# Splitting the KV high and low buffers into per-chunk tensors, with a new SBUF layout and chunked XK evacuation

A Trainium2 kernel in raw Bass, reviewed for correctness before it was run.

## The reference

~~~python
import numpy as np
import jax
import jax.numpy as jnp
def _softmax(x, axis=-1):
    return jax.nn.softmax(x, axis=axis)
def _gelu(x):
    return jax.nn.gelu(x, approximate=True)
def _silu(x):
    return jax.nn.silu(x)
def _sigmoid(x):
    return jax.nn.sigmoid(x)
def _layernorm(x, axis=-1, eps=1e-05):
    m = jnp.mean(x, axis=axis, keepdims=True)
    v = jnp.var(x, axis=axis, keepdims=True)
    return (x - m) / jnp.sqrt(v + eps)
def _scatter_add(tgt, idx, src, axis=0):
    return tgt.at[idx].add(src)
def _segment_sum(src, seg, n):
    return jax.ops.segment_sum(src, seg, n)
kernel_name = 'mk_recurrent_d1_jaxref_r4_306570'
def setup_inputs(seed: int=0):
    np.random.seed(seed)
    _w = jnp.asarray
    def _L0_attn_setup():
        import jax, jax.numpy as jnp
        import numpy as np
        D_MODEL = 256
        D_FF = 1024
        FFN_H = int(2 * D_FF / 3)
        B, S = (4, 1024)
        LN_EPS = 1e-05
        ATTN_EPS = 1e-06
        def layer_norm(x, g, b):
            mu = jnp.mean(x, axis=-1, keepdims=True)
            var = jnp.mean(jnp.square(x - mu), axis=-1, keepdims=True)
            return (x - mu) * jax.lax.rsqrt(var + LN_EPS) * g + b
        key = jax.random.key(seed)
        ks = jax.random.split(key, 16)
        s = 0.02
        return {'x': jax.random.normal(ks[0], (B, S, D_MODEL), dtype=jnp.float32), 'Wqkv': jax.random.normal(ks[1], (D_MODEL, 3 * D_MODEL), dtype=jnp.float32) * s, 'bqkv': jnp.zeros((3 * D_MODEL,), jnp.float32), 'Wg': jax.random.normal(ks[2], (D_MODEL, FFN_H), dtype=jnp.float32) * s, 'bg': jnp.zeros((FFN_H,), jnp.float32), 'Wu': jax.random.normal(ks[3], (D_MODEL, FFN_H), dtype=jnp.float32) * s, 'bu': jnp.zeros((FFN_H,), jnp.float32), 'Wd': jax.random.normal(ks[4], (FFN_H, D_MODEL), dtype=jnp.float32) * s, 'bd': jnp.zeros((D_MODEL,), jnp.float32), 'g1': jnp.ones((D_MODEL,), jnp.float32), 'b1': jnp.zeros((D_MODEL,), jnp.float32), 'g2': jnp.ones((D_MODEL,), jnp.float32), 'b2': jnp.zeros((D_MODEL,), jnp.float32)}
    _L0_attn_in = _L0_attn_setup()
    def _L0_ffn_setup():
        import jax, jax.numpy as jnp
        import numpy as np
        EPS = 1e-05
        @jax.custom_vjp
        def ste_quantize(w):
            scale = jnp.maximum(jnp.mean(jnp.abs(w)), EPS)
            return jnp.clip(jnp.round(w / scale), -1.0, 1.0)
        def _ste_fwd(w):
            return (ste_quantize(w), None)
        def _ste_bwd(_, g):
            return (g,)
        ste_quantize.defvjp(_ste_fwd, _ste_bwd)
        key = jax.random.key(seed)
        k1, k2 = jax.random.split(key)
        x = jax.random.normal(k1, (8, 2048, 256), dtype=jnp.float32)
        weight = jax.random.normal(k2, (256, 256), dtype=jnp.float32) * 0.02
        return {'x': x, 'weight': weight}
    _L0_ffn_in = _L0_ffn_setup()
    _d = {'L0_attn_x': _L0_attn_in['x'], 'L0_attn_Wqkv': _L0_attn_in['Wqkv'], 'L0_attn_bqkv': _L0_attn_in['bqkv'], 'L0_attn_Wg': _L0_attn_in['Wg'], 'L0_attn_bg': _L0_attn_in['bg'], 'L0_attn_Wu': _L0_attn_in['Wu'], 'L0_attn_bu': _L0_attn_in['bu'], 'L0_attn_Wd': _L0_attn_in['Wd'], 'L0_attn_bd': _L0_attn_in['bd'], 'L0_attn_g1': _L0_attn_in['g1'], 'L0_attn_b1': _L0_attn_in['b1'], 'L0_attn_g2': _L0_attn_in['g2'], 'L0_attn_b2': _L0_attn_in['b2'], 'L0_ffn_weight': _L0_ffn_in['weight']}
    _x0 = _d['L0_attn_x']
    _d['L0_attn_x'] = jax.random.normal(jax.random.fold_in(jax.random.key(seed), 1), (8, 2048, 256), dtype=_x0.dtype)
    del _x0
    return _d
def reference(L0_attn_x, L0_attn_Wqkv, L0_attn_bqkv, L0_attn_Wg, L0_attn_bg, L0_attn_Wu, L0_attn_bu, L0_attn_Wd, L0_attn_bd, L0_attn_g1, L0_attn_b1, L0_attn_g2, L0_attn_b2, L0_ffn_weight):
    def _L0_attn_ref(x, Wqkv, bqkv, Wg, bg, Wu, bu, Wd, bd, g1, b1, g2, b2):
        import jax, jax.numpy as jnp
        import numpy as np
        D_MODEL = 256
        D_FF = 1024
        FFN_H = int(2 * D_FF / 3)
        B, S = (4, 1024)
        LN_EPS = 1e-05
        ATTN_EPS = 1e-06
        def layer_norm(x, g, b):
            mu = jnp.mean(x, axis=-1, keepdims=True)
            var = jnp.mean(jnp.square(x - mu), axis=-1, keepdims=True)
            return (x - mu) * jax.lax.rsqrt(var + LN_EPS) * g + b
        qkv = jnp.einsum('bsd,de->bse', x, Wqkv) + bqkv
        q, k, v = jnp.split(qkv, 3, axis=-1)
        qp = jax.nn.elu(q) + 1.0
        kp = jax.nn.elu(k) + 1.0
        kv = jnp.einsum('bsd,bse->bde', kp, v)
        num = jnp.einsum('bsd,bde->bse', qp, kv)
        k_sum = jnp.sum(kp, axis=1)
        den = jnp.einsum('bsd,bd->bs', qp, k_sum)[..., None]
        attn = num / (den + ATTN_EPS)
        x = layer_norm(x + attn, g1, b1)
        gate = jnp.einsum('bsd,dh->bsh', x, Wg) + bg
        up = jnp.einsum('bsd,dh->bsh', x, Wu) + bu
        ffn = jnp.einsum('bsh,hd->bsd', jax.nn.silu(gate) * up, Wd) + bd
        return layer_norm(x + ffn, g2, b2)
    def _L0_ffn_ref(x, weight):
        import jax, jax.numpy as jnp
        import numpy as np
        EPS = 1e-05
        @jax.custom_vjp
        def ste_quantize(w):
            scale = jnp.maximum(jnp.mean(jnp.abs(w)), EPS)
            return jnp.clip(jnp.round(w / scale), -1.0, 1.0)
        def _ste_fwd(w):
            return (ste_quantize(w), None)
        def _ste_bwd(_, g):
            return (g,)
        ste_quantize.defvjp(_ste_fwd, _ste_bwd)
        w_ternary = ste_quantize(weight)
        scale = jnp.maximum(jnp.mean(jnp.abs(weight)), EPS)
        return jnp.einsum('bsi,oi->bso', x, w_ternary * scale)
    x = L0_attn_x
    xn = _layernorm(x, axis=-1)
    s = _L0_attn_ref(xn, L0_attn_Wqkv, L0_attn_bqkv, L0_attn_Wg, L0_attn_bg, L0_attn_Wu, L0_attn_bu, L0_attn_Wd, L0_attn_bd, L0_attn_g1, L0_attn_b1, L0_attn_g2, L0_attn_b2)
    g = _silu(_L0_ffn_ref(xn, L0_ffn_weight))
    x = x + s * g
    return x
_drawn_inputs = setup_inputs
def setup_inputs(seed=0):
    import zlib
    import numpy as np
    out = dict(_drawn_inputs(seed))
    spreads = {'L0_attn_bqkv': (0.0, 0.714),
     'L0_attn_bg': (0.0, 2.0),
     'L0_attn_bu': (0.0, 2.0),
     'L0_attn_bd': (0.0, 2.0),
     'L0_attn_g1': (1.0, 0.6),
     'L0_attn_b1': (0.0, 0.8),
     'L0_attn_g2': (1.0, 0.6),
     'L0_attn_b2': (0.0, 0.681)}
    factors = {'L0_attn_Wqkv': 53.608, 'L0_attn_Wg': 8.0, 'L0_attn_Wu': 8.0, 'L0_attn_Wd': 8.0}
    for name, (base, spread) in spreads.items():
        noise = np.random.default_rng([zlib.crc32(name.encode()), seed]).standard_normal(out[name].shape)
        drawn = base * np.exp(spread * noise) if base else spread * noise
        out[name] = jnp.asarray(drawn.astype(out[name].dtype))
    for name, factor in factors.items():
        out[name] = (out[name] * factor).astype(out[name].dtype)
    return out
~~~

## The kernel before

This version passed the check below.

Parts that the change does not touch are left out, as marked.

~~~python
from contextlib import ExitStack
import concourse.bass as bass
from concourse import mybir
P = 128
D = 256
DC = D // P
H = 682
HF = H // P
HT = H - HF * P
HC = HF + 1
UT = 64
MAIN = 32
REM = HT - MAIN
TH = MAIN + 3 * REM
BIAS = UT + TH
BATCH, SEQ = 8, 2048
TOK = 512
TILES = TOK // P
PAIRS = TILES // 2
GROUPS = BATCH * SEQ // TOK
GPB = SEQ // TOK
LEAD = GPB + 1
PLAIN = GPB
KVW = D + 2
SHIFT = 8
LN_EPS = 1e-5
ATTN_EPS = 1e-6
SCALE_EPS = 1e-5
RING = 5
HRING = 3
KP = 2
KU = 1
SG = 3
RZ = 3
LN0 = LEAD + 1
FIRST_WARM = 3
WARM_PRODUCTS = 3
FIRST_PRODUCTS = 8
FIRST_OUT = 2
XT = LEAD
TURNED = LEAD
ZT0 = 1
ZT1 = GROUPS - 1
BLOCK = 32
# ... lines 45 to 48 left out
LATE_D = 4
TENSOR_JOBS = steps("""
    K 0, D 4, KV 0, KV 1, D 5, K 1, N 0, N 1, N 2, N 3, G 0, U 0, G 1, U 1, G 2, B 0, U 2, Q 0, Q 1,
    B 1, G 3, D 0, D 1, U 3, G 4, XK 0, U 4, XK 1, XK 2, XK 3, GU 5, D 2, TZ 0, TZ 1, D 3""")
SCALAR_STEPS = steps("""
# ... lines 54 to 58 left out
VECTOR_STEPS = steps("""
# ... lines 60 to 64 left out
GPSIMD_STEPS = steps("""
# ... lines 66 to 69 left out
END_JOBS = steps("""
    D 4, D 5, G 0, U 0, G 1, U 1, G 2, D 0, U 2, G 3, D 1, U 3, G 4, D 2, U 4, GU 5, D 3""")
END_SCALAR = steps("""
# ... lines 73 to 75 left out
END_VECTOR = steps("""
    zT_low 0, zT_low 1, ffn_rows 0, h_rows 0, ffn_rows 1, h_low 0, last_stats 0, h_rows 1, h_low 1,
    last_shift 0, h_rows 2, h_low 2, h_rows 3, h_rows 4, h_low 3, h_low 4, h_rows 5, h_low 5""")
END_GPSIMD = steps("""
# ... lines 80 to 82 left out
DRAIN_VECTOR = steps("""
    ffn_rows 0, ffn_rows 1, last_stats 0, end_rows 0""")
FILL_JOBS = fill("""
# ... lines 86 to 91 left out
FILL_SCALAR = fill("""
# ... lines 93 to 102 left out
FILL_VECTOR = fill("""
# ... lines 104 to 114 left out
FILL_GPSIMD = fill("""
# ... lines 116 to 134 left out
def schedule(i):
# ... lines 136 to 139 left out
    for kind, n in order_of(i, FILL_JOBS, TENSOR_JOBS, END_JOBS):
        g = {"K": a, "Q": q + 1, "XK": a, "TX": a + 1, "G": f, "U": f, "GU": f, "D": f - 1 if n >= LATE_D else f}.get(kind, q)
        if kind == "TZ" and ZT0 <= g < ZT1:
            continue
        if 0 <= g < GROUPS and (kind != "KV" or q % GPB == 0) and (kind, g, n) not in FILL_JOBS:
            jobs.append((kind, g, n))
    return jobs
VECTORS = 7
HIDDEN_VECTORS = 8
GU_LOADS = 10
D_LOADS = 11
ITERATIONS = range(-1, GROUPS + 1)
SETUP_JOBS = ("setup_bias_0", "setup_bias_1", "setup_bias_2", "setup_sum", "setup_transposes")
OWN_BANK = ("D", "XK")
JOBS = [j for i in ITERATIONS for j in schedule(i) if j[0] not in OWN_BANK + SETUP_JOBS]
WARMS = [j for j in JOBS if j[0] == "warm"]
FILLED = FILL_JOBS + FILL_SCALAR + FILL_VECTOR + FILL_GPSIMD
NUMBER = {j: n for n, j in enumerate(JOBS)}
def build_kernel(nc, x, wqkv, bqkv, wg, bg, wu, bu, wd, bd, g1, b1, g2, b2, wt, out):
    f32, f32r = mybir.dt.float32, mybir.dt.float32r
    ALU, ACT = mybir.AluOpType, mybir.ActivationFunctionType
    x_v = x.rearrange("b s d -> (b s) d").rearrange("(g t p) d -> g p t d", t=TILES, p=P)
    out_v = out.rearrange("b s d -> (b s) d").rearrange("(g t p) d -> g p t d", t=TILES, p=P)
    def row(v):
        return v.rearrange("(a n) -> a n", a=1)
    ctx = ExitStack()
    with ctx:
        def sb(name, shape, dt=f32):
            return ctx.enter_context(nc.sbuf_tensor(name, shape, dt))
        def sem(name):
            return ctx.enter_context(nc.semaphore(name))
        NGU = (2 * HF + 1) * P
        hb = sb("hb", [P, 2 * HC])
        rstd0 = sb("rstd0", [P, LN0, TILES])
        wk_h = sb("wk_h", [P, DC, D], f32r)
        wk_l = sb("wk_l", [P, DC, D], f32r)
        tern = sb("tern", [P, DC, D], f32r)
        kp_h = sb("kp_h", [P, TILES, D], f32r)
        kp_l = sb("kp_l", [P, TILES, D], f32r)
        wd_h = sb("wd_h", [P, HC, D], f32r)
        wd_l = sb("wd_l", [P, HF, D], f32r)
        hb0 = sb("hb0", [P, 2 * HC])
        wq_h = sb("wq_h", [P, DC, D], f32r)
        wq_l = sb("wq_l", [P, DC, D], f32r)
        xT_h = sb("xT_h", [P, XT, DC, TOK], f32r)
        xT_l = sb("xT_l", [P, XT, DC, TOK], f32r)
        h_h = sb("h_h", [P, HRING, TOK], f32r)
        h_l = sb("h_l", [P, HRING, TOK], f32r)
        ht = sb("ht", [P, TOK], f32r)
        zT_h = sb("zT_h", [P, DC, TOK], f32r)
        zT_l = sb("zT_l", [P, DC, TOK], f32r)
        xn_h = sb("xn_h", [P, TILES, D], f32r)
        xn_l = sb("xn_l", [P, TILES, D], f32r)
        wgu_h = sb("wgu_h", [P, DC, NGU], f32r)
        wgu_l = sb("wgu_l", [P, DC, NGU], f32r)
        qp_h = sb("qp_h", [P, DC, TOK + SHIFT], f32r)
        consts = sb("consts", [P, 4])
        nmr0 = sb("nmr0", [P, LN0, TILES])
        kv_h = sb("kv_h", [P, DC, D + SHIFT], f32r)
        qp_l = sb("qp_l", [P, DC, TOK + SHIFT], f32r)
        masks = sb("masks", [P, 2])
        mv = sb("mv", [P, 3, TILES, 2])
        kv_l = sb("kv_l", [P, DC, D + SHIFT], f32r)
        norm1 = sb("norm1", [P, 2, TILES])
        norm2 = sb("norm2", [P, 2, TILES])
        den = sb("den", [P, 2, 2])
        hb1 = sb("hb1", [P, 2 * HC])
        ve = sb("ve", [P, 3, TILES])
        vecs = sb("vecs", [P, 5, DC])
        tscale = sb("tscale", [P, 4])
        st = sb("st", [P, 3, TILES, 6])
        ident = sb("ident", [P, P])
        wv_h = sb("wv_h", [P, DC, D], f32r)
        wv_l = sb("wv_l", [P, DC, D], f32r)
        bvb = sb("bvb", [P, D])
        bk1b = sb("bk1b", [P, D])
        g1b = sb("g1b", [P, D])
        g2b = sb("g2b", [P, D])
        b2b = sb("b2b", [P, D])
        xa = sb("xa", [P, 2, TILES, D])
        xn = sb("xn", [P, TILES, D])
        kp = sb("kp", [P, KP, 2, D])
        ku = sb("ku", [P, KU, 2, D])
        ksum = sb("ksum", [P, 2, D])
        xq = sb("xq", [P, 3, TILES, D])
        qp = sb("qp", [P, DC, TOK])
        rz = sb("rz", [P, RZ, TILES, D])
        sg = sb("sg", [P, SG, TILES, D])
        hs = sb("hs", [P, 2, TOK])
        ones, one_zero, neg_half = consts[:, 0:1], consts[:, 1:3], consts[:, 3:4]
        bq, bq1, nbq, g1c, b1c = (vecs[:, n, :] for n in range(5))
        less_h, less_w = masks[:, 0:1], masks[:, 1:2]
        rstd1, nmr1 = norm1[:, 0, :], norm1[:, 1, :]
        rstd2, nmr2 = norm2[:, 0, :], norm2[:, 1, :]
        bank = [ctx.enter_context(nc.psum_tensor(f"bank{n}", [P, 512], f32)) for n in range(RING)]
        xk_bank = ctx.enter_context(nc.psum_tensor("xk_bank", [P, 512], f32))
        d_bank = [ctx.enter_context(nc.psum_tensor(f"d_bank{n}", [P, 512], f32)) for n in range(2)]
        s_w = {n: sem("s_load_" + n) for n in ("k", "q", "t", "bk", "gu", "d", "v")}
        s_clear = sem("s_clear")
        s_mask = sem("s_mask")
        s_vec = sem("s_vec")
        s_hvec = sem("s_hvec")
        s_x0 = [sem(f"s_x0_{p}") for p in range(PAIRS)]
        s_b1w = sem("s_b1w")
        s_hb1 = sem("s_hb1")
        s_xa = [sem(f"s_xa{n}") for n in range(2)]
        s_xq = [sem(f"s_xq{n}") for n in range(3)]
        s_out = [sem(f"s_out{n}") for n in range(RZ)]
# ... lines 248 to 253 left out
        names = ("warm first_act first_warm w_bq1 w_bk w_qkh w_qkl w_abs w_sum w_scale w_half "
                 "w_vh w_vl w_neg w_tern w_ternT w_tern_r w_b1w w_row w_hb w_guh w_gul w_db w_dh w_dl w_dt "
                 "bn0 ag0 ve0 rs0 xn nm0 xh xl tn tz TX xTh xTl K k1 mK eK kp kph kpl ks XK xk xkl KV kv kvh kvl "
                 "Q mQ eQ qp qph qpl N d1 d2 xr r bn1 ag1 ve1 rs1 nm1 z TZ zTh zTl zg B sg "
                 "G GU S h hh hl ha D r2 bn2 ag2 ve2 rs2 nm2 n2 a b c o bs gs xb a_last o_last").split()
        S = {n: sem("s_" + n) for n in names}
        def parts3(hi_l, lo_l, hi_r, lo_r):
            return ((hi_l, hi_r), (lo_l, hi_r), (hi_l, lo_r))
        def job_bank(kind, g, n):
            return bank[NUMBER[kind, g, n] % RING]
        def hidden(g, c):
            return job_bank("U", g, c) if c < HF else hs[:, (HC * g + c) % 2, :]
        def normed(g):
            return xq[:, 0, :, :] if g < PLAIN and g % 2 else xn[:, :, :]
# ... lines 268 to 273 left out
            return g if g < ZT0 else g - ZT1 + ZT0
        def turns(g):
            return len(range(TURNED + (g - TURNED) % 2, g + 1, 2))
        def freed(kind, g, n):
            return {
                "TX": ("xTl", PAIRS * g + n + 1), "K": ("k1", PAIRS * g + n + 1),
                "Q": ("qp", DC * g + n + 1), "KV": ("kvl", DC * (g // GPB) + n + 1),
                "N": ("r", TILES * g + n + 1), "TZ": ("zTl", PAIRS * g + n + 1),
                "B": ("sg", PAIRS * g + n + 1), "G": ("S", HC * g + n + 1),
                "warm": ("warm", WARMS.index((kind, g, n)) + 1 if kind == "warm" else 0),
                "U": ("hl", HC * g + n + 1), "GU": ("h", HC * g + n + 1),
            }[kind]
        bias_line = xq[:, 1:3, :, :].rearrange("p a t d -> p (a t d)")[0:1, 0:NGU]
        b1w = nc.dram_tensor("b1w", (NGU,), f32, kind="Internal").ap()
        turned = nc.dram_tensor("turned", (2, D, TOK), f32, kind="Internal").ap()
        z_turned = nc.dram_tensor("z_turned", (2, D, TOK), f32, kind="Internal").ap()
        ROW_PARTS = [slice(at, min(at + 512, NGU)) for at in range(0, NGU, 512)]
        block = ctx.enter_context(nc.Block())
        xk_h, xk_l = kv_h[:, :, 0:D], kv_l[:, :, 0:D]
        raw_v = xq[:, 1:3, :, :].rearrange("p a t d -> p (a t d)")[:, NGU:NGU + DC * D].rearrange("p (c n) -> p c n", c=DC)
        raw_qk = qp
        raw_t = hs
        rz_row = rz[:, :, :, :].rearrange("p a t d -> p (a t d)")
        raw_all = rz_row[:, 0:DC * NGU].rearrange("p (c n) -> p c n", c=DC)
        raw_gu, raw_tail = raw_all[:, :, 0:2 * HF * P], raw_all[:, :, 2 * HF * P:NGU]
        raw_d = sg[:, :, :, :].rearrange("p a t d -> p (a t) d")
        def run_steps(order, table):
            done = () if table["at"] < 0 else FILLED
            for name, *at in order:
                g, step = table[name] if len(at) == 1 else (at[0], table[name][1])
                if name.startswith("setup_"):
                    step()
                elif 0 <= g < GROUPS and (name, g, at[-1]) not in done:
                    step(g, at[-1])
        @block.sync
        def _(eng):
            def load_xa(g):
# ... lines 311 to 345 left out
            for p in range(PAIRS):
                pair = slice(2 * p, 2 * p + 2)
                eng.dma_start(xa[:, 0, pair, :], x_v[0][:, pair, :]).then_inc(s_x0[p], 16)
            eng.dma_start(raw_qk[:, :, D:2 * D], rows(wqkv[:, D:2 * D])).then_inc(s_w["k"], 16)
            load_xa(1)
# ... lines 351 to 428 left out
        def _(eng):
# ... lines 430 to 446 left out
            def rstd(k, g, dst):
                eng.wait_ge(S[f"ve{k}"], g + 1 + (k == 0))
                if k == 0 and g >= LN0:
                    eng.wait_ge(S["xr"], TILES * (g - LN0 + 1))
                if k == 1:
                    eng.wait_ge(S["z"], TILES * g)
# ... lines 453 to 457 left out
            def xn_low(g, p):
# ... lines 459 to 464 left out
                eng.tensor_tensor(xn_l[:, t, :], xn[:, t, :], xn_h[:, t, :].bitcast(f32),
                                  ALU.subtract).then_inc(S["xl"], 1)
            def sum_k(g, t):
                n, slot = TILES * g + t, (g // GPB) % 2
                part = kp[:, (n // 2) % KP, t % 2, :]
                eng.wait_ge(S["kp"], n // 2 + 1)
                if g % GPB == 0 and t == 0:
                    if g >= 2 * GPB:
                        eng.wait_ge(S["KV"], DC * (g // GPB - 1))
                    eng.tensor_copy(ksum[:, slot, :], part).then_inc(S["ks"], 1)
                else:
# ... lines 476 to 548 left out
            def setup_d_low():
                eng.wait_ge(S["w_dh"], 1)
                eng.tensor_tensor(wd_l[:, 0:HF, :], raw_d[:, 0:HF, :], wd_h[:, 0:HF, :].bitcast(f32),
                                  ALU.subtract).then_inc(S["w_dl"], 1)
            for i in ITERATIONS:
                a, q, f, last = i + LEAD, i + 1, i, i - 1
# ... lines 555 to 562 left out
        def _(eng):
            def act(out_, in_, func, name, **kw):
                return eng.activation(out_, in_, func, **kw).then_inc(S[name], 1)
            eng.wait_ge(s_cst, 2)
# ... lines 567 to 641 left out
            def last_rows(g, t):
                if g < GROUPS - 1:
                    eng.wait_ge(S["nm2"], g + 1)
                    act(rz[:, g % RZ, t, :], rz[:, g % RZ, t, :], ACT.Identity, "n2",
                        scale=rstd2[:, t:t + 1], bias=nmr2[:, t:t + 1])
            def zT_high(g, n):
# ... lines 648 to 650 left out
                else:
                    eng.wait_ge(S["TZ"], PAIRS * of_z(g) + n + 1)
                    to = zT_h[:, :, n * D:(n + 1) * D]
                    source = job_bank("TZ", g, n)[:, :].rearrange("p (c n) -> p c n", c=DC)
                if g:
                    eng.wait_ge(S["GU"], g)
                act(to, source, ACT.Copy, "zTh")
            def silu_gate(g, c):
                n, rows = HC * g + c, P if c < HF else TH
                if c < HF:
                    eng.wait_ge(S["G"], 2 * (HF * g + c) + 1)
                    src = job_bank("G", g, c)
                else:
                    eng.wait_ge(S["GU"], g + 1)
                    src = job_bank("GU", g, c)
                if n >= 2:
                    eng.wait_ge(S["h"], n - 1)
                if c == 1 and g:
                    eng.wait_ge(S["hl"], HC * g)
                    eng.wait_ge(S["ha"], 2 * g)
                act(hs[0:rows, n % 2, :], src[0:rows, :], ACT.Silu, "S", bias=hb[0:rows, c:c + 1])
            def h_high(g, c):
                n, rows = HC * g + c, P if c < HF else TH
# ... lines 674 to 678 left out
                        eng.wait_ge(S["D"], HC * gb + cb + 1)
                    dst = h_h[:, m % HRING, :]
                else:
                    if g:
                        eng.wait_ge(S["D"], HC * g)
                    dst = ht[UT:UT + rows, :]
                act(dst, hidden(g, c)[0:rows, :], ACT.Copy, "hh")
            def tail_last(g, _):
                if g == GROUPS - 1:
                    eng.wait_ge(S["h"], HC * (g + 1))
                    eng.wait_ge(S["D"], HC * g)
                    eng.wait_ge(S["ha"], 2 * g + 1)
                    act(ht[MAIN:2 * MAIN, :], hs[0:MAIN, (HC * g + HF) % 2, :], ACT.Copy, "ha")
            def xk_copy(g, _):
                if g % GPB == 0:
                    eng.wait_ge(S["XK"], TILES * (g + GPB))
                    if g:
                        eng.wait_ge(S["N"], TILES * g)
                    act(xk_h, xk_bank[:, :].rearrange("p (c n) -> p c n", c=DC), ACT.Copy, "xk")
            def kv_high(g, c):
                if g % GPB == 0:
                    eng.wait_ge(S["kv"], DC * (g // GPB) + c + 1)
                    eng.wait_ge(S["KV"], DC * (g // GPB + 1))
                    act(kv_h[:, c, 0:KVW], job_bank("KV", g, c)[:, 0:KVW], ACT.Copy, "kvh")
            def silu_tern(g, p):
                eng.wait_ge(S["B"], PAIRS * g + p + 1)
                if g == 0:
                    eng.wait_ge(S["w_dl"], 1)
                if g == 1:
                    eng.wait_ge(S["w_dt"], 1)
                if g >= SG:
                    eng.wait_ge(S["c"], TILES * (g - SG) + 2 * p + 2)
                act(sg[:, g % SG, 2 * p:2 * p + 2, :],
                    job_bank("B", g, p)[:, :].rearrange("p (t n) -> p t n", t=2),
                    ACT.Silu, "sg", scale=tscale[:, 1:2])
            def gu_high(c):
                eng.wait_ge(s_w["gu"], 16 * GU_LOADS)
                eng.wait_ge(s_vec, 16 * VECTORS)
                act(wgu_h[:, c, :], raw_all[:, c, :], ACT.Copy, "w_guh", scale=g1c[:, c:c + 1])
            def setup_q_high():
                eng.wait_ge(s_w["q"], 16)
                act(wq_h[:, :, :], raw_qk[:, :, 0:D], ACT.Copy, "w_qkh")
            def setup_abs():
                eng.wait_ge(s_w["t"], 16)
                act(raw_t[:, :, D:2 * D], raw_t[:, :, 0:D], ACT.Abs, "w_abs", accum_out=tscale[:, 2:3])
            def row_copy(n):
                eng.wait_ge(S["w_b1w"], n + 1)
                w = ROW_PARTS[n]
                act(bias_line[:, w], d_bank[n % 2][0:1, 0:w.stop - w.start], ACT.Copy, "w_row")
            def setup_v_high():
                eng.wait_ge(s_w["v"], 16)
                act(wv_h[:, :, :], raw_v, ACT.Copy, "w_vh")
            def setup_d_high():
                eng.wait_ge(S["w_db"], 1)
                act(wd_h[:, :, :], raw_d[:, 0:HC, :], ACT.Copy, "w_dh")
            def setup_k_high():
                eng.wait_ge(s_w["k"], 16)
                act(wk_h[:, :, :], raw_qk[:, :, D:2 * D], ACT.Copy, "w_qkh")
            for i in ITERATIONS:
                a, q, f, last = i + LEAD, i + 1, i, i - 1
# ... lines 739 to 750 left out
        def _(eng):
# ... lines 752 to 756 left out
            def aggregate(k, g):
                for t in range(TILES):
                    eng.wait_ge(S[f"bn{k}"], TILES * g + t + 1)
                    if g and t == 0:
                        eng.wait_ge(S[f"nm{k}"], g + (k == 0))
                    eng.bn_aggr(mv[:, k, t, :], st[:, k, t, :]).then_inc(S[f"ag{k}"], 1)
                eng.wait_ge(S[f"ag{k}"], TILES * (g + 1))
                if g:
                    eng.wait_ge(S[f"rs{k}"], g + (k == 0))
                eng.tensor_scalar(ve[:, k, :], mv[:, k, :, 1], LN_EPS, None, ALU.add)\
                   .then_inc(S[f"ve{k}"], 1)
            def first_stats(p):
                pair = slice(2 * p, 2 * p + 2)
# ... lines 770 to 772 left out
                for t in (2 * p, 2 * p + 1):
                    eng.wait_ge(S["bn0"], t + 1)
                    eng.bn_aggr(mv[:, 0, t, :], st[:, 0, t, :]).then_inc(S["ag0"], 1)
                eng.wait_ge(S["ag0"], 2 * p + 2)
                eng.tensor_scalar(ve[:, 0, pair], mv[:, 0, pair, 1], LN_EPS, None, ALU.add).then_inc(S["ve0"], 1)
            def first_norm(p):
                eng.wait_ge(S["rs0"], p + 1)
                pair = slice(2 * p, 2 * p + 2)
                eng.scalar_tensor_tensor(out=nmr0[:, 0, pair], in0=mv[:, 0, pair, 0], scalar=-1.0,
                                         in1=rstd0[:, 0, pair], op0=ALU.mult, op1=ALU.mult).then_inc(S["nm0"], 1)
            def a_stats(g, p=0):
                if g == 0:
# ... lines 785 to 789 left out
            def a_norm(g, p=0):
# ... lines 791 to 801 left out
                for t in range(TILES if g >= PLAIN else 0):
                    eng.tensor_scalar(normed(g)[:, t, :], xa[:, g % 2, t, :], mv[:, 0, t, 0:1],
                                      rstd0[:, g % LN0, t:t + 1], ALU.subtract, ALU.mult).then_inc(S["xn"], 1)
                if g >= LN0:
                    eng.wait_ge(S["xr"], TILES * (g - LN0 + 1))
                eng.scalar_tensor_tensor(out=nmr0[:, g % LN0, :], in0=mv[:, 0, :, 0], scalar=-1.0,
                                         in1=rstd0[:, g % LN0, :], op0=ALU.mult, op1=ALU.mult).then_inc(S["nm0"], 1)
            def x_turn(g, _=0):
                if g >= TURNED:
# ... lines 811 to 814 left out
            def x_low(g, c):
                if g >= TURNED:
                    eng.wait_ge(S["xTh"], DC * g + c + 1)
                    eng.tensor_tensor(in_blocks(xT_l[:, g % XT, c, :]), landed(g, c),
                                      in_blocks(xT_h[:, g % XT, c, :]).bitcast(f32),
                                      ALU.subtract).then_inc(S["xTl"], 1)
            def xT_low(g, p):
                if g >= TURNED:
# ... lines 823 to 825 left out
                eng.tensor_tensor(xT_l[:, g % XT, :, cols],
                                  job_bank("TX", g, p)[:, :].rearrange("p (c n) -> p c n", c=DC),
                                  xT_h[:, g % XT, :, cols].bitcast(f32), ALU.subtract).then_inc(S["xTl"], 1)
            def k_add(g, p):
                n = PAIRS * g + p
# ... lines 831 to 844 left out
            def k_low(g, p):
# ... lines 846 to 850 left out
                eng.tensor_tensor(kp_l[:, pair, :], kp[:, n % KP, :, :], kp_h[:, pair, :].bitcast(f32),
                                  ALU.subtract).then_inc(S["kpl"], 1)
            def q_elu(g, c):
                n = DC * g + c
# ... lines 855 to 858 left out
            def q_low(g, c):
                eng.wait_ge(S["qph"], DC * g + c + 1)
                eng.tensor_tensor(qp_l[:, c, 0:TOK], qp[:, c, :], qp_h[:, c, 0:TOK].bitcast(f32),
                                  ALU.subtract).then_inc(S["qpl"], 1)
            def attn(g, t):
                n, num = TILES * g + t, job_bank("N", g, t)
# ... lines 865 to 891 left out
            def zT_low(g, n):
# ... lines 893 to 895 left out
                else:
                    cols = slice(n * D, (n + 1) * D)
                    to, high = zT_l[:, :, cols], zT_h[:, :, cols]
                    source = job_bank("TZ", g, n)[:, :].rearrange("p (c n) -> p c n", c=DC)
                eng.tensor_tensor(to, source, high.bitcast(f32), ALU.subtract).then_inc(S["zTl"], 1)
            def h_rows(g, c):
                n, rows = HC * g + c, P if c < HF else TH
# ... lines 903 to 908 left out
                eng.scalar_tensor_tensor(out=hidden(g, c)[0:rows, :], in0=up,
                                         scalar=hb[0:rows, HC + c:HC + c + 1],
                                         in1=hs[0:rows, n % 2, :], op0=ALU.add, op1=ALU.mult)\
                   .then_inc(S["h"], 1)
            def h_low(g, c):
                n, rows = HC * g + c, P if c < HF else TH
                eng.wait_ge(S["hh"], n + 1)
                if c < HF:
                    slot = (HF * g + c) % HRING
                    eng.tensor_tensor(h_l[:, slot, :], hidden(g, c)[:, :], h_h[:, slot, :].bitcast(f32),
                                      ALU.subtract).then_inc(S["hl"], 1)
                else:
                    part = ht[UT:UT + TH, :]
# ... lines 922 to 924 left out
            def ffn_rows(g, p):
                eng.wait_ge(S["D"], HC * (g + 1) + (p if g == GROUPS - 1 else 0))
                eng.wait_ge(S["zg"], TILES * g + 2 * p + 2)
                pair = rz[:, g % RZ, 2 * p:2 * p + 2, :]
                eng.tensor_tensor(pair, d_bank[p][:, :].rearrange("p (t n) -> p t n", t=2), pair,
                                  ALU.add).then_inc(S["r2"], 1)
            def last_stats(g, _=0):
# ... lines 932 to 935 left out
            def last_shift(g, _=0):
                if g < GROUPS - 1:
                    eng.wait_ge(S["rs2"], g + 1)
                    if g:
                        eng.wait_ge(S["n2"], TILES * g)
                    eng.scalar_tensor_tensor(out=nmr2[:, :], in0=mv[:, 2, :, 0], scalar=-1.0,
                                             in1=rstd2[:, :], op0=ALU.mult, op1=ALU.mult).then_inc(S["nm2"], 1)
            def end_rows(g, _=0):
                eng.wait_ge(S["ag2"], TILES * (g + 1))
                eng.wait_ge(S["gs"], 1)
                for t in range(TILES):
                    row_ = rz[:, g % RZ, t, :]
                    eng.scalar_tensor_tensor(out=row_, in0=row_, scalar=mv[:, 2, t, 0:1], in1=sg[:, g % SG, t, :],
                                             op0=ALU.subtract, op1=ALU.mult).then_inc(S["a_last"], 1)
                eng.wait_ge(S["rs2"], g + 1)
                eng.wait_ge(S["xb"], 1)
                for t in range(TILES):
                    row_ = rz[:, g % RZ, t, :]
                    eng.wait_ge(S["a_last"], t + 1)
                    eng.scalar_tensor_tensor(out=row_, in0=row_, scalar=rstd2[:, t:t + 1], in1=xq[:, g % 3, t, :],
                                             op0=ALU.mult, op1=ALU.add).then_inc(S["o_last"], 1)
            def xk_low(g, _=0):
                if g % GPB == 0:
                    eng.wait_ge(S["xk"], g // GPB + 1)
                    eng.tensor_tensor(xk_l, xk_bank[:, :].rearrange("p (c n) -> p c n", c=DC),
                                      xk_h.bitcast(f32), ALU.subtract).then_inc(S["xkl"], 1)
            def setup_v_low():
                eng.wait_ge(S["w_vh"], 1)
                eng.tensor_tensor(wv_l[:, :, :], raw_v, wv_h[:, :, :].bitcast(f32), ALU.subtract).then_inc(S["w_vl"], 1)
            def kv_bias(g, c):
                if g % GPB == 0:
                    eng.wait_ge(S["KV"], DC * (g // GPB) + c + 1)
                    kv = job_bank("KV", g, c)
                    eng.scalar_tensor_tensor(out=kv[:, 0:D], in0=bvb[:, :], scalar=kv[:, D:D + 1],
                                             in1=kv[:, 0:D], op0=ALU.mult, op1=ALU.add).then_inc(S["kv"], 1)
            def kv_low(g, c):
                if g % GPB == 0:
                    eng.wait_ge(S["kvh"], DC * (g // GPB) + c + 1)
                    eng.tensor_tensor(kv_l[:, c, 0:KVW], job_bank("KV", g, c)[:, 0:KVW],
                                      kv_h[:, c, 0:KVW].bitcast(f32), ALU.subtract).then_inc(S["kvl"], 1)
            def setup_bk():
                eng.wait_ge(s_w["bk"], 16)
                eng.tensor_scalar(bk1b[:, :], bk1b[:, :], 1.0, None, ALU.add).then_inc(S["w_bk"], 1)
            def setup_qk_low(half):
                w = slice(half * D, (half + 1) * D)
                eng.wait_ge(S["w_qkh"], 2 - half)
                high, low = ((wq_h, wq_l), (wk_h, wk_l))[half]
                eng.tensor_tensor(low[:, :, :], raw_qk[:, :, w], high[:, :, :].bitcast(f32),
                                  ALU.subtract).then_inc(S["w_qkl"], 1)
            def setup_bq():
                eng.wait_ge(s_vec, 16 * VECTORS)
                eng.tensor_scalar(bq1[:, :], bq[:, :], 1.0, None, ALU.add).then_inc(S["w_bq1"], 1)
                eng.tensor_scalar(nbq[:, :], bq[:, :], -1.0, None, ALU.mult).then_inc(S["w_bq1"], 1)
            def setup_ternary():
                eng.wait_ge(S["w_sum"], 1)
                eng.tensor_scalar(tscale[:, 1:2], d_bank[1][:, 0:1], 1.0 / (D * D), SCALE_EPS,
                                  ALU.mult, ALU.max).then_inc(S["w_scale"], 1)
                eng.wait_ge(S["w_scale"], 1)
                eng.tensor_scalar(tscale[:, 0:1], tscale[:, 1:2], 0.5, None, ALU.mult)\
                   .then_inc(S["w_half"], 1)
                eng.wait_ge(S["w_half"], 1)
# ... lines 997 to 999 left out
                eng.scalar_tensor_tensor(out=raw_t[:, :, 0:D], in0=raw_t[:, :, 0:D], scalar=tscale[:, 0:1],
                                         in1=raw_t[:, :, D:2 * D], op0=ALU.is_gt, op1=ALU.subtract)\
                   .then_inc(S["w_tern"], 1)
            def setup_ternary_parts():
# ... lines 1004 to 1006 left out
            def setup_hidden_biases():
                eng.wait_ge(s_vec, 16 * VECTORS)
                eng.wait_ge(s_hvec, 16 * HIDDEN_VECTORS)
                eng.wait_ge(s_hb1, 16 * 4)
                eng.tensor_tensor(cols(hb)[:, :, 0:HF], cols(hb1)[:, :, 0:HF],
                                  cols(hb0)[:, :, 0:HF], ALU.add).then_inc(S["w_hb"], 1)
                eng.tensor_tensor(cols(hb)[0:TH, :, HF:HC], cols(hb1)[0:TH, :, HF:HC],
                                  cols(hb0)[0:TH, :, HF:HC], ALU.add).then_inc(S["w_hb"], 1)
            def setup_gu_low(c):
                eng.wait_ge(S["w_guh"], c + 1)
                eng.scalar_tensor_tensor(out=wgu_l[:, c, :], in0=raw_all[:, c, :], scalar=g1c[:, c:c + 1],
                                         in1=wgu_h[:, c, :].bitcast(f32), op0=ALU.mult, op1=ALU.subtract)\
                   .then_inc(S["w_gul"], 1)
            def setup_d_bias():
# ... lines 1021 to 1048 left out
        def _(eng):
# ... lines 1050 to 1070 left out
            def K(g, p, dst):
# ... lines 1072 to 1074 left out
                for t in range(2):
                    products(dst[:, t * D:(t + 1) * D], [
                        pair for c, (xh, xl) in enumerate(x_parts(g, 2 * p + t))
                        for pair in parts3(xh, xl, wk_h[:, c, :], wk_l[:, c, :])], "K" if t else None)
            def B(g, p, dst):
                if g == 0 and p == 0:
                    eng.wait_ge(S["w_tern_r"], 1)
                for t in range(2):
                    products(dst[:, t * D:(t + 1) * D],
                             [(part, tern[:, c, :]) for c, parts in enumerate(x_parts(g, 2 * p + t))
                              for part in parts], "B" if t else None)
            def Q(g, c, dst):
                eng.wait_ge(S["xTl"], PAIRS * (g + 1))
                if g == 0:
                    eng.wait_ge(S["w_qkl"], 2)
                w = slice(c * P, (c + 1) * P)
                products(dst[:, :], [
                    pair for k in range(DC)
                    for pair in parts3(wq_h[:, k, w], wq_l[:, k, w],
                                       xT_h[:, g % XT, k, :], xT_l[:, g % XT, k, :])], "Q")
            def XK(g, t):
                n, of = TILES * (g % GPB) + t, TILES * GPB
                pair = PAIRS * g + t // 2
                if g < PLAIN:
                    eng.wait_ge(S["kp"], pair + 1)
                else:
                    eng.wait_ge(S["kpl"], pair - PAIRS * PLAIN + 1)
                    eng.wait_ge(S["xl"], pair - PAIRS * PLAIN + 1)
                if g == 0 and t == 0:
                    eng.wait_ge(S["first_warm"], 1)
                if n == 0:
                    eng.wait_ge(S["xkl"], g // GPB)
                for c in range(DC):
                    w = slice(c * P, (c + 1) * P)
                    products(xk_bank[:, c * D:(c + 1) * D],
                             ((normed(g)[:, t, w], kp[:, pair % KP, t % 2, :]),) if g < PLAIN else
                             parts3(xn_h[:, t, w], xn_l[:, t, w], kp_h[:, t, :], kp_l[:, t, :]),
                             "XK" if c == DC - 1 else None, first=n == 0 and c == 0,
                             last=n == of - 1, skip_group_check=True)
            def KV(g, c, dst):
                batch = g // GPB
                eng.wait_ge(S["xkl"], batch + 1)
                eng.wait_ge(S["ks"], TILES * (g + GPB))
                if g == 0:
                    eng.wait_ge(S["w_vl"], 1)
                w = slice(c * P, (c + 1) * P)
                products(dst[:, 0:D], [
                    pair for k in range(DC)
                    for pair in parts3(xk_h[:, k, w], xk_l[:, k, w], wv_h[:, k, :], wv_l[:, k, :])], None)
                products(dst[:, D:KVW], [(ksum[:, batch % 2, w], one_zero[:, :])], "KV")
            def N(g, t, dst):
                eng.wait_ge(S["qpl"], DC * (g + 1))
                eng.wait_ge(S["kvl"], DC * (g // GPB + 1))
                s = slice(t * P, (t + 1) * P)
                products(dst[:, 0:KVW], [
                    pair for c in range(DC)
                    for pair in parts3(qp_h[:, c, s], qp_l[:, c, s], kv_h[:, c, 0:KVW], kv_l[:, c, 0:KVW])], "N")
            def gate_or_up(g, at, dst, name):
                eng.wait_ge(S["zTl"], PAIRS * (g + 1))
                if g == 0 and at == 0:
                    eng.wait_ge(S["w_gul"], 2)
                w = slice(at, at + P)
                products(dst[:, :], [
                    pair for k in range(DC)
                    for pair in parts3(wgu_h[:, k, w], wgu_l[:, k, w], zT_h[:, k, :], zT_l[:, k, :])], name)
            def G(g, c, dst):
                gate_or_up(g, c * P, dst, "G")
            def U(g, c, dst):
                gate_or_up(g, (HF + c) * P, dst, "G")
            def GU(g, c, dst):
                gate_or_up(g, 2 * HF * P, dst, "GU")
            def Dn(g, c):
                eng.wait_ge(S["hl"], HC * g + c + 1)
                if c == 0:
                    eng.wait_ge(S["r2"], PAIRS * g)
# ... lines 1150 to 1155 left out
                for t in range(TILES):
                    s = slice(t * P, (t + 1) * P)
                    if c < HF:
                        pairs = parts3(h_h[:, slot, s], h_l[:, slot, s], wd_h[:, c, :], wd_l[:, c, :])
                    else:
                        pairs = ((ht[:, s], wd_h[:, c, :]),)
                    products(d_bank[t // 2][:, (t % 2) * D:(t % 2 + 1) * D],
                             pairs, "D" if t == TILES - 1 or (g == GROUPS - 1 and c == HF and t % 2) else None, first=c == 0 and t % 2 == 0,
                             last=c == HC - 1, skip_group_check=True)
            def bias_row(n):
# ... lines 1166 to 1207 left out
_INS = ["L0_attn_x", "L0_attn_Wqkv", "L0_attn_bqkv", "L0_attn_Wg", "L0_attn_bg", "L0_attn_Wu", "L0_attn_bu",
        "L0_attn_Wd", "L0_attn_bd", "L0_attn_g1", "L0_attn_b1", "L0_attn_g2", "L0_attn_b2", "L0_ffn_weight"]
_OUT = (BATCH, SEQ, D)
def kernel(**inputs):
# ... lines 1212 to 1217 left out
    for name in _INS:
        a = _np.ascontiguousarray(inputs[name])
        arrays[f"in_{name}_dram"] = a
        args.append(nc.dram_tensor(f"in_{name}_dram", a.shape, _mybir.dt.from_np(a.dtype), kind="ExternalInput").ap())
    args.append(nc.dram_tensor("out_dram", _OUT, _mybir.dt.float32, kind="ExternalOutput").ap())
# ... lines 1223 to 1226 left out
~~~

## The change

The change replaces the padded `kv_h` and `kv_l` tensors with four tensors of width `KVW`, one per chunk and half, and uses small tensors as spacers between them. This sets the operand start addresses without `SHIFT` padding. `qp_h` and `qp_l` also lose their padding. Because the two XK chunks no longer form one destination, `xk_copy` and `xk_low` now run once per chunk, and the `xk` and `xkl` counts scale by `DC`.

~~~diff
--- before.py
+++ after.py
@@ -21,9 +21,8 @@
 GPB = SEQ // TOK
 LEAD = GPB + 1
 PLAIN = GPB
 KVW = D + 2
-SHIFT = 8
 LN_EPS = 1e-5
 ATTN_EPS = 1e-6
 SCALE_EPS = 1e-5
 RING = 5
@@ -168,18 +167,30 @@
             return ctx.enter_context(nc.sbuf_tensor(name, shape, dt))
         def sem(name):
             return ctx.enter_context(nc.semaphore(name))
         NGU = (2 * HF + 1) * P
-        hb = sb("hb", [P, 2 * HC])
-        rstd0 = sb("rstd0", [P, LN0, TILES])
         wk_h = sb("wk_h", [P, DC, D], f32r)
         wk_l = sb("wk_l", [P, DC, D], f32r)
         tern = sb("tern", [P, DC, D], f32r)
         kp_h = sb("kp_h", [P, TILES, D], f32r)
         kp_l = sb("kp_l", [P, TILES, D], f32r)
         wd_h = sb("wd_h", [P, HC, D], f32r)
         wd_l = sb("wd_l", [P, HF, D], f32r)
+        kv_h0 = sb("kv_h0", [P, KVW], f32r)
+        rstd0 = sb("rstd0", [P, LN0, TILES])
+        hb = sb("hb", [P, 2 * HC])
         hb0 = sb("hb0", [P, 2 * HC])
+        kv_h1 = sb("kv_h1", [P, KVW], f32r)
+        nmr0 = sb("nmr0", [P, LN0, TILES])
+        hb1 = sb("hb1", [P, 2 * HC])
+        ve = sb("ve", [P, 3, TILES])
+        kv_l0 = sb("kv_l0", [P, KVW], f32r)
+        mv = sb("mv", [P, 3, TILES, 2])
+        vecs = sb("vecs", [P, 5, DC])
+        consts = sb("consts", [P, 4])
+        masks = sb("masks", [P, 2])
+        kv_l1 = sb("kv_l1", [P, KVW], f32r)
+        norm1 = sb("norm1", [P, 2, TILES])
         wq_h = sb("wq_h", [P, DC, D], f32r)
         wq_l = sb("wq_l", [P, DC, D], f32r)
         xT_h = sb("xT_h", [P, XT, DC, TOK], f32r)
         xT_l = sb("xT_l", [P, XT, DC, TOK], f32r)
@@ -191,22 +202,12 @@
         xn_h = sb("xn_h", [P, TILES, D], f32r)
         xn_l = sb("xn_l", [P, TILES, D], f32r)
         wgu_h = sb("wgu_h", [P, DC, NGU], f32r)
         wgu_l = sb("wgu_l", [P, DC, NGU], f32r)
-        qp_h = sb("qp_h", [P, DC, TOK + SHIFT], f32r)
-        consts = sb("consts", [P, 4])
-        nmr0 = sb("nmr0", [P, LN0, TILES])
-        kv_h = sb("kv_h", [P, DC, D + SHIFT], f32r)
-        qp_l = sb("qp_l", [P, DC, TOK + SHIFT], f32r)
-        masks = sb("masks", [P, 2])
-        mv = sb("mv", [P, 3, TILES, 2])
-        kv_l = sb("kv_l", [P, DC, D + SHIFT], f32r)
-        norm1 = sb("norm1", [P, 2, TILES])
+        qp_h = sb("qp_h", [P, DC, TOK], f32r)
+        qp_l = sb("qp_l", [P, DC, TOK], f32r)
         norm2 = sb("norm2", [P, 2, TILES])
         den = sb("den", [P, 2, 2])
-        hb1 = sb("hb1", [P, 2 * HC])
-        ve = sb("ve", [P, 3, TILES])
-        vecs = sb("vecs", [P, 5, DC])
         tscale = sb("tscale", [P, 4])
         st = sb("st", [P, 3, TILES, 6])
         ident = sb("ident", [P, P])
         wv_h = sb("wv_h", [P, DC, D], f32r)
@@ -225,8 +226,9 @@
         qp = sb("qp", [P, DC, TOK])
         rz = sb("rz", [P, RZ, TILES, D])
         sg = sb("sg", [P, SG, TILES, D])
         hs = sb("hs", [P, 2, TOK])
+        kv_h, kv_l = (kv_h0, kv_h1), (kv_l0, kv_l1)
         ones, one_zero, neg_half = consts[:, 0:1], consts[:, 1:3], consts[:, 3:4]
         bq, bq1, nbq, g1c, b1c = (vecs[:, n, :] for n in range(5))
         less_h, less_w = masks[:, 0:1], masks[:, 1:2]
         rstd1, nmr1 = norm1[:, 0, :], norm1[:, 1, :]
@@ -288,9 +290,9 @@
         turned = nc.dram_tensor("turned", (2, D, TOK), f32, kind="Internal").ap()
         z_turned = nc.dram_tensor("z_turned", (2, D, TOK), f32, kind="Internal").ap()
         ROW_PARTS = [slice(at, min(at + 512, NGU)) for at in range(0, NGU, 512)]
         block = ctx.enter_context(nc.Block())
-        xk_h, xk_l = kv_h[:, :, 0:D], kv_l[:, :, 0:D]
+        xk_h, xk_l = [kv_h[c][:, 0:D] for c in range(DC)], [kv_l[c][:, 0:D] for c in range(DC)]
         raw_v = xq[:, 1:3, :, :].rearrange("p a t d -> p (a t d)")[:, NGU:NGU + DC * D].rearrange("p (c n) -> p c n", c=DC)
         raw_qk = qp
         raw_t = hs
         rz_row = rz[:, :, :, :].rearrange("p a t d -> p (a t d)")
@@ -693,14 +695,15 @@
                 if g % GPB == 0:
                     eng.wait_ge(S["XK"], TILES * (g + GPB))
                     if g:
                         eng.wait_ge(S["N"], TILES * g)
-                    act(xk_h, xk_bank[:, :].rearrange("p (c n) -> p c n", c=DC), ACT.Copy, "xk")
+                    for c in range(DC):
+                        act(xk_h[c], xk_bank[:, c * D:(c + 1) * D], ACT.Copy, "xk")
             def kv_high(g, c):
                 if g % GPB == 0:
                     eng.wait_ge(S["kv"], DC * (g // GPB) + c + 1)
                     eng.wait_ge(S["KV"], DC * (g // GPB + 1))
-                    act(kv_h[:, c, 0:KVW], job_bank("KV", g, c)[:, 0:KVW], ACT.Copy, "kvh")
+                    act(kv_h[c][:, 0:KVW], job_bank("KV", g, c)[:, 0:KVW], ACT.Copy, "kvh")
             def silu_tern(g, p):
                 eng.wait_ge(S["B"], PAIRS * g + p + 1)
                 if g == 0:
                     eng.wait_ge(S["w_dl"], 1)
@@ -955,11 +958,12 @@
                     eng.scalar_tensor_tensor(out=row_, in0=row_, scalar=rstd2[:, t:t + 1], in1=xq[:, g % 3, t, :],
                                              op0=ALU.mult, op1=ALU.add).then_inc(S["o_last"], 1)
             def xk_low(g, _=0):
                 if g % GPB == 0:
-                    eng.wait_ge(S["xk"], g // GPB + 1)
-                    eng.tensor_tensor(xk_l, xk_bank[:, :].rearrange("p (c n) -> p c n", c=DC),
-                                      xk_h.bitcast(f32), ALU.subtract).then_inc(S["xkl"], 1)
+                    for c in range(DC):
+                        eng.wait_ge(S["xk"], DC * (g // GPB) + c + 1)
+                        eng.tensor_tensor(xk_l[c], xk_bank[:, c * D:(c + 1) * D], xk_h[c].bitcast(f32),
+                                          ALU.subtract).then_inc(S["xkl"], 1)
             def setup_v_low():
                 eng.wait_ge(S["w_vh"], 1)
                 eng.tensor_tensor(wv_l[:, :, :], raw_v, wv_h[:, :, :].bitcast(f32), ALU.subtract).then_inc(S["w_vl"], 1)
             def kv_bias(g, c):
@@ -970,10 +974,10 @@
                                              in1=kv[:, 0:D], op0=ALU.mult, op1=ALU.add).then_inc(S["kv"], 1)
             def kv_low(g, c):
                 if g % GPB == 0:
                     eng.wait_ge(S["kvh"], DC * (g // GPB) + c + 1)
-                    eng.tensor_tensor(kv_l[:, c, 0:KVW], job_bank("KV", g, c)[:, 0:KVW],
-                                      kv_h[:, c, 0:KVW].bitcast(f32), ALU.subtract).then_inc(S["kvl"], 1)
+                    eng.tensor_tensor(kv_l[c][:, 0:KVW], job_bank("KV", g, c)[:, 0:KVW],
+                                      kv_h[c][:, 0:KVW].bitcast(f32), ALU.subtract).then_inc(S["kvl"], 1)
             def setup_bk():
                 eng.wait_ge(s_w["bk"], 16)
                 eng.tensor_scalar(bk1b[:, :], bk1b[:, :], 1.0, None, ALU.add).then_inc(S["w_bk"], 1)
             def setup_qk_low(half):
@@ -1102,9 +1106,9 @@
                     eng.wait_ge(S["xl"], pair - PAIRS * PLAIN + 1)
                 if g == 0 and t == 0:
                     eng.wait_ge(S["first_warm"], 1)
                 if n == 0:
-                    eng.wait_ge(S["xkl"], g // GPB)
+                    eng.wait_ge(S["xkl"], DC * (g // GPB))
                 for c in range(DC):
                     w = slice(c * P, (c + 1) * P)
                     products(xk_bank[:, c * D:(c + 1) * D],
                              ((normed(g)[:, t, w], kp[:, pair % KP, t % 2, :]),) if g < PLAIN else
@@ -1112,24 +1116,24 @@
                              "XK" if c == DC - 1 else None, first=n == 0 and c == 0,
                              last=n == of - 1, skip_group_check=True)
             def KV(g, c, dst):
                 batch = g // GPB
-                eng.wait_ge(S["xkl"], batch + 1)
+                eng.wait_ge(S["xkl"], DC * (batch + 1))
                 eng.wait_ge(S["ks"], TILES * (g + GPB))
                 if g == 0:
                     eng.wait_ge(S["w_vl"], 1)
                 w = slice(c * P, (c + 1) * P)
                 products(dst[:, 0:D], [
                     pair for k in range(DC)
-                    for pair in parts3(xk_h[:, k, w], xk_l[:, k, w], wv_h[:, k, :], wv_l[:, k, :])], None)
+                    for pair in parts3(xk_h[k][:, w], xk_l[k][:, w], wv_h[:, k, :], wv_l[:, k, :])], None)
                 products(dst[:, D:KVW], [(ksum[:, batch % 2, w], one_zero[:, :])], "KV")
             def N(g, t, dst):
                 eng.wait_ge(S["qpl"], DC * (g + 1))
                 eng.wait_ge(S["kvl"], DC * (g // GPB + 1))
                 s = slice(t * P, (t + 1) * P)
                 products(dst[:, 0:KVW], [
                     pair for c in range(DC)
-                    for pair in parts3(qp_h[:, c, s], qp_l[:, c, s], kv_h[:, c, 0:KVW], kv_l[:, c, 0:KVW])], "N")
+                    for pair in parts3(qp_h[:, c, s], qp_l[:, c, s], kv_h[c][:, 0:KVW], kv_l[c][:, 0:KVW])], "N")
             def gate_or_up(g, at, dst, name):
                 eng.wait_ge(S["zTl"], PAIRS * (g + 1))
                 if g == 0 and at == 0:
                     eng.wait_ge(S["w_gul"], 2)
~~~

## The check

The check is the build for the chip, then a run in the instruction-level simulator with its race detector on. The run must end, and the outputs must be finite and agree with the reference within bounds. The ways it can end:

A. it passes
B. a data race: two accesses to the same memory (SBUF, PSUM or DRAM) that nothing orders, a PSUM bank conflict among them
C. a semaphore race: a wait that different increments can meet, or an increment or clear that is not ordered with a wait and can change what the wait sees
D. deadlock or hang: instructions wait on each other for ever, whether the build finds the cycle, the simulator stops, or the run times out
E. NaN or inf turns up in an output or on the way
F. wrong values: finite, but they differ from the reference by more than the check allows
G. a read of memory that was never written or still holds another tile's data, or an access out of bounds
H. the build refuses the kernel: no space, an operand or instruction that the hardware rules do not allow, or a check of the builder such as low-precision accumulation
I. the chip stops the program with an error

## The review, before the run

**SBUF space.** With 32-byte padding, each KV tensor takes 1032 → 1056 bytes, so the four take 4224, the same as before. `qp_h` and `qp_l` give back 128 bytes. My total is 212,672 bytes per partition against about 212,992 usable. It is tight but smaller than the version that passed.

**Shapes.** `kv_h[c][:, 0:KVW]`, `xk_h[k][:, w]` and `xk_h[c].bitcast(f32)` are plain 2-D access patterns, the first two with the same element counts as before. `xk_bank[:, c * D:(c + 1) * D]` matches the columns XK writes for chunk c. KV and N read only columns that were written. Safe.

**Counts.** `DC` is 2.
- ACT raises `xk` twice per batch. `xk_low` waits for `DC * (g // GPB) + c + 1`, which is 1 and 2, then 3 and 4, up to 15 and 16.
- DVE raises `xkl` twice per batch. KV waits for `DC * (batch + 1)`, so both halves exist before it reads.
- The first XK of batch b waits for `DC * (g // GPB)`, so both halves of the previous batch have been read before the bank is overwritten.
- `kvh` and `kvl` already counted two per batch and keep their values.

Each semaphore has one incrementing engine and monotone targets. No deadlock or semaphore race is visible.

**SBUF reuse.**
- `xk_copy` overwrites `kv_h` after `eng.wait_ge(S["N"], TILES * g)`, so the previous batch's readers are done.
- `xk_low` overwrites `kv_l` behind `xk`, which inherits that wait.
- `kv_high` overwrites the xk halves only after `KV` reaches `DC * (g // GPB + 1)`. `kv_low` follows `kvh`.

All are ordered.

**PSUM, `xk_bank`.** This is the doubtful place. The tensor is `[P, 512]` f32, exactly one 2 KiB bank, and both chunks live in it on all four quadrants.

Before, one ACT instruction read the whole bank and raised `xk`. DVE then read the bank after `eng.wait_ge(S["xk"], g // GPB + 1)`, so the two engines were strictly serial.

Now ACT issues two copies back to back:
1. Chunk 0 reads columns 0–255 and raises `xk` to 2b+1.
2. Chunk 1 reads columns 256–511 and raises it to 2b+2.

DVE's first `xk_low` waits only for 2b+1. It then reads columns 0–255 of the same bank, and nothing orders that read against ACT's second copy. By the Trainium skill's ScalarE table, a 256-column copy out of PSUM takes (172+256)/1.2 ≈ 357 ns. A DVE already waiting on `xk` would start inside that window. This can recur in each of the eight batches.

The columns are disjoint, so no byte is raced. However, the Trainium skill's PSUM page says two engines on one bank and quadrant collide even when both only read and their columns differ. The chip does not arbitrate, and the readers may get wrong data.

The neighbouring code visibly respects the bank rule:
- `kv_high` and `kv_low` work on a separate `job_bank` for each c.
- K and B raise their semaphore only after both halves of a bank are written.
- The last group's `D` increments are split by `d_bank`, not by column.

The second `xk_low` is safe because it waits for 2b+2. Waiting for `DC * (g // GPB + 1)` before the first subtract would restore the old order.

**Numerics.** The values and the high/low split are unchanged. Wrong values would come only through a collision.

**Least trust.** `eng.wait_ge(S["xk"], DC * (g // GPB) + c + 1)` in `xk_low`, against the loop in `xk_copy`. The remaining uncertainty is whether the detector counts two reads of one bank as a conflict. No visible line closes this gap.

A 0.36, B 0.55, C 0.01, D 0.02, E 0.01, F 0.01, G 0.01, H 0.02, I 0.01

Forecast: B

## The result

The version failed with a data race.

~~~text
PsumBankConflict: PSUM bank conflict (core 0): DVE READ(xk_bank) and the earlier Activation READ(xk_bank) both use PSUM bank 5, partitions 0-31, and nothing orders them: the earlier instruction is Activation instruction #62 and engine DVE is only synchronized with Activation instructions through #61. Two engines may not access one 2048-byte PSUM bank within the same 32-partition quadrant at the same time, reads included and whether or not their bytes overlap (here partitions 0-127 on Activation and 0-127 on DVE): the bank is one single-ported RAM per partition and the hardware does not arbitrate. On trn2 the NEFF runs to completion and NRT reports TRAINIUM_NC_ERROR_TYPE_PSUM_COLLISION (NRT_EXEC_COMPLETED_WITH_ERR, code 1004), a colliding read can return corrupted data and a colliding Activation or DVE write is mostly dropped; measured for every pairing of a PE write, an Activation read or write and a DVE read or write in one block, clean across quadrants and across banks. Order the two with a semaphore wait, or put them on different banks. (neuron-cc's scheduler fences such pairs, in a pass concourse does not run; Tile serializes the accesses to each PSUM bank.)
Prior Instruction I-3471 : ACT Activation out=[dt.float32r@kv_h1_set:[[258, 128], [1, 256]]] in=[dt.float32@xk_bank_set+256:[[512, 128], [1, 256]], 0, 1, 0] func=ActivationFunctionType.Copy  update:S[s_xk]++1
Current Instruction I-7622 : DVE TensorTensor wait:S[s_xk]>=1 out=[dt.float32r@kv_l0_set:[[258, 128], [1, 256]]] in=[dt.float32@xk_bank_set:[[512, 128], [1, 256]], dt.float32@kv_h0_set:[[258, 128], [1, 256]]] op=AluOpType.subtract  update:S[s_xkl]++1
  F
~~~

## The repair

A later version passed the same check. Against the failing version:

~~~diff
--- before.py
+++ after.py
@@ -953,20 +953,20 @@
                 eng.wait_ge(S["rs2"], g + 1)
                 eng.wait_ge(S["xb"], 1)
                 for t in range(TILES):
                     row_ = rz[:, g % RZ, t, :]
                     eng.wait_ge(S["a_last"], t + 1)
                     eng.scalar_tensor_tensor(out=row_, in0=row_, scalar=rstd2[:, t:t + 1], in1=xq[:, g % 3, t, :],
                                              op0=ALU.mult, op1=ALU.add).then_inc(S["o_last"], 1)
             def xk_low(g, _=0):
                 if g % GPB == 0:
+                    eng.wait_ge(S["xk"], DC * (g // GPB + 1))
                     for c in range(DC):
-                        eng.wait_ge(S["xk"], DC * (g // GPB) + c + 1)
                         eng.tensor_tensor(xk_l[c], xk_bank[:, c * D:(c + 1) * D], xk_h[c].bitcast(f32),
                                           ALU.subtract).then_inc(S["xkl"], 1)
             def setup_v_low():
                 eng.wait_ge(S["w_vh"], 1)
                 eng.tensor_tensor(wv_l[:, :, :], raw_v, wv_h[:, :, :].bitcast(f32), ALU.subtract).then_inc(S["w_vl"], 1)
             def kv_bias(g, c):
                 if g % GPB == 0:
                     eng.wait_ge(S["KV"], DC * (g // GPB) + c + 1)
                     kv = job_bank("KV", g, c)
~~~

## Why

`xk_bank` is a `[P, 512]` f32 PSUM tensor, so each partition holds 512 × 4 = 2048 bytes. That is one whole bank, and both XK chunks live in it: columns 0–255 and 256–511.

Before the change, one Activation instruction copied the whole bank and raised `xk` once. DVE waited for `g // GPB + 1`, so its subtract began after the only Activation read had finished. One increment covered every Activation access to the bank.

The change turned that copy into a loop, `for c in range(DC): act(xk_h[c], xk_bank[:, c * D:(c + 1) * D], ACT.Copy, "xk")`. It split the DVE side the same way, with `eng.wait_ge(S["xk"], DC * (g // GPB) + c + 1)`. With `DC` = 2, batch 0 runs as follows:

1. Activation reads columns 0–255 into `kv_h0` and raises `xk` to 1.
2. Activation reads columns 256–511 into `kv_h1` and will raise `xk` to 2 when it finishes.
3. DVE waits only for `xk` ≥ 1, then reads columns 0–255 and writes `kv_l0`.

Nothing orders steps 2 and 3. The wait gives chunk 0 its data dependency, but leaves DVE's read free to overlap Activation's second read of the same bank.

The message shows this pair. The prior instruction reads `xk_bank_set+256` and writes `kv_h1`. The current one carries `wait:S[s_xk]>=1` and writes `kv_l0`. A target of 1 comes only from `g // GPB` = 0 and `c` = 0. The detector adds that DVE "is only synchronized with Activation instructions through #61", while the second copy is #62. The bytes are disjoint, so this is not a byte race; the conflict is over the bank.

The second subtract was already safe: it waits for 2b + 2 in batch b, and both copies are then done. `xk_low` has the same waits in every batch, with targets 2b + 1 and 2b + 2, and no printed line closes the gap there; the step lists are left out. The message printed covers batch 0 only.

The repair moves one wait out of the loop: `eng.wait_ge(S["xk"], DC * (g // GPB + 1))` now stands before both subtracts. Its target in batch b is 2b + 2, the count after both copies. Both copies finish before either subtract starts, so the old order is back. This cures the cause: the two engines can no longer be in the bank together at this point.

The other direction was and stays ordered. The next batch's first XK waits for `xkl` ≥ `DC * (g // GPB)`, so both subtracts are done before TensorE writes the bank again, and the next `xk_copy` waits on `XK`.

Nothing else in the change had to be undone. The new tensor order, the four `KVW` tensors, the unpadded `qp_h` and `qp_l`, the two-instruction copy and subtract, and the doubled `xkl` targets in XK and KV all remain in the version that passed. `kv_high` and `kv_low` are also chunked, but each chunk has its own `KV` job and `kv_high` waits for both.

The evidence does not show how long the two reads would overlap, or whether the repair costs time against the failing version. Putting the two XK chunks in different banks would also separate the engines, but `bank`, `xk_bank` and `d_bank` already take all eight banks, and each chunk would then need its own `first`; not run.

## On a chip

Yes, it could do harm on a chip. The Trainium skill's PSUM page reports that a ScalarE read and a VectorE read overlapping on one bank and quadrant raise `PSUM_COLLISION`, disjoint columns included, with status 1004, and that colliding readers mostly get wrong data; the tool message agrees on the error and says that a colliding read can return corrupted data. No chip run of this kernel is shown, so whether the two reads would meet in time is open.

## The review in hindsight

The review named the fault and chose the right letter. The deciding step was to put `xk_bank` in a single 2 KiB bank first and then ask which Activation accesses an `xk` count of 2b+1 covers: one copy out of two. It also proposed the wait that the repair uses.

It could have been surer. It kept 0.36 for a pass on "whether the detector counts two reads of one bank as a conflict". The bank rule it had just cited includes reads against reads, and the outcome list puts a PSUM bank conflict under data races.

The 357 ns estimate was not needed for the forecast. The message rests on missing order (`nothing orders them`), and the wait target, read against the loop in `xk_copy`, points to that without a duration.

## What to carry to other kernels

When one PSUM evacuation is split into chunks, check whether the chunks share a bank and quadrant before giving the consumer on another engine per-chunk waits. A wait that covers a chunk's bytes need not cover the producer's later access to the same bank, and reads by two engines that overlap in time there conflict even when their columns are disjoint. Check that the consumer waits for the producer's last access to that bank, or that the chunks lie in different banks, and that the next write of a bank waits for the consumer.
